# A change to a kernel

A Trainium2 kernel in Tile. Each change is traced through the code before it is run; then its result is given, and at the end why.

## The inputs

From the reference program:

~~~python
kernel_name = 'mk_cond_seq_d4_seqx_r4_2796f5'
~~~

The reference program's inputs, by name, type and shape:

~~~text
x: float32 [4, 512, 288]
cond_1152: float32 [4, 288]
L0_cond_w_adaln: float32 [288, 1728]
L0_cond_b_adaln: float32 [1728]
L0_cond_w_qkv: float32 [288, 864]
L0_cond_b_qkv: float32 [864]
L0_cond_w_proj: float32 [288, 288]
L0_cond_b_proj: float32 [288]
L0_cond_w_gate: float32 [288, 4]
L0_cond_w1: float32 [4, 288, 1152]
L0_cond_b1: float32 [4, 1152]
L0_cond_w2: float32 [4, 1152, 288]
L0_cond_b2: float32 [4, 288]
L1_cond_W_qkv: float32 [288, 864]
L1_cond_b_qkv: float32 [864]
L1_cond_W_proj: float32 [288, 288]
L1_cond_b_proj: float32 [288]
L1_cond_W_fc1: float32 [288, 1152]
L1_cond_b_fc1: float32 [1152]
L1_cond_W_fc2: float32 [1152, 288]
L1_cond_b_fc2: float32 [288]
L1_cond_W_ada: float32 [288, 1728]
L1_cond_b_ada: float32 [1728]
L2_cond_qkv_w: float32 [288, 864]
L2_cond_qkv_b: float32 [864]
L2_cond_proj_w: float32 [288, 288]
L2_cond_proj_b: float32 [288]
L2_cond_fc1_w: float32 [288, 1152]
L2_cond_fc1_b: float32 [1152]
L2_cond_fc2_w: float32 [1152, 288]
L2_cond_fc2_b: float32 [288]
L2_cond_ada_w: float32 [288, 1728]
L2_cond_ada_b: float32 [1728]
L3_cond_qkv_w: float32 [288, 864]
L3_cond_qkv_b: float32 [864]
L3_cond_out_w: float32 [288, 288]
L3_cond_out_b: float32 [288]
L3_cond_w1: float32 [288, 1152]
L3_cond_b1: float32 [1152]
L3_cond_w2: float32 [1152, 288]
L3_cond_b2: float32 [288]
L3_cond_ada_w: float32 [288, 1728]
L3_cond_ada_b: float32 [1728]
~~~

## The kernel

This version passes the check below. Parts that the changes do not touch are left out, as marked.

~~~python
from contextlib import ExitStack
import numpy as np
import concourse.bass as bass
import concourse.tile as tile
from concourse import mybir
from concourse._compat import with_exitstack
from concourse.masks import make_identity
F32 = mybir.dt.float32
AF = mybir.ActivationFunctionType
ALU = mybir.AluOpType
AX = mybir.AxisListType
B, S, C = 4, 512, 288
NH, HD = 16, 18
NE = 4
FF = 4 * C
P = 128
KP = 96
NK = C // KP
HP = 32
HG = P // HP
NG = NH // HG
NT = B * S // P
TB = S // P
NF = FF // P
NL = 4
EPS = 1e-6
ONE = HD
SCALE = HD**-0.5
OVER_HEADS = 2
KF = 2
RC = C - KF * P
NR = 3
CX = KF * P + NR * RC
HO = HD + 1
UQ = 2 * HG * HO
NQ = NG * UQ
NQB = -(-NQ // P)
LEAD = 6
N_UNITS = B * NG
N_STEPS = N_UNITS * TB
ATT_GAPS = 2 * (LEAD + N_STEPS + 1)
MLP_GAPS = 2 * NF
# ... lines 43 to 49 stand in the diff
@with_exitstack
def tile_dit_blocks(ctx: ExitStack, tc: tile.TileContext, x_in, cond_t, sel_den, sel_b, w_gate, layers, out):
    nc = tc.nc
    const = ctx.enter_context(tc.tile_pool(name="const", bufs=1))
    wpool = ctx.enter_context(tc.tile_pool(name="wpool", bufs=1))
    work = ctx.enter_context(tc.tile_pool(name="work", bufs=2))
    small = ctx.enter_context(tc.tile_pool(name="small", bufs=2))
    psum = ctx.enter_context(tc.tile_pool(name="psum", bufs=1, space=bass.MemoryType.PSUM))
    dram = ctx.enter_context(tc.tile_pool(name="dram", bufs=2, space=bass.MemoryType.DRAM))
    ctx.enter_context(tc.manual_schedule())
    banks = psum.tile([P, 8, 512], F32, name="banks")
    n_layers = len(layers)
    flow = {"now": 0, "turn": 0, "others": (6, 7), "credit": 0.0, "rate": 0.0}
    chain, beside = [], []
    ready = {}
    products, lanes, loads, spreads = [], [], [], []
    open_product, open_lane, open_load, open_spread = [], [], [], []
    WAIT = "wait"
    BANK = "bank"
    def mark(key, delay=1):
        ready[key] = flow["now"] + delay
    def other():
        flow["turn"] += 1
        free = flow["others"]
        return banks[:, free[flow["turn"] % len(free)], :]
    def task(where, due, reads, gen):
        where.append((due, reads, gen))
        where.sort(key=lambda item: item[0])
    def take(where, late_only):
        for i, (due, reads, gen) in enumerate(where):
            if late_only and due > flow["now"]:
                return None
            if all(ready.get(key, 1 << 30) <= flow["now"] for key in reads):
                return where.pop(i)
        return None
    def fill(where, started, us):
        while True:
            if not started:
                item = take(where, us <= 0)
                if item is None:
                    return
                started.append(item)
            if us <= 0 and started[0][0] > flow["now"]:
# ... lines 93 to 95 left out
            except StopIteration:
                started.pop()
                continue
            if took is WAIT:
                return
            us -= took
    def gap(us):
        flow["now"] += 1
        before = flow["turn"]
        wanted = any(item[1] for item in chain)
        fill(products, open_product, 0.0 if wanted else us)
        used = flow["turn"] != before or bool(open_product)
        fill(lanes, open_lane, 0.7)
        fill(loads, open_load, 1000.0)
        fill(spreads, open_spread, 1000.0)
        if chain or beside:
            close()
            follow(used)
    def follow(used):
        flow["credit"] = min(flow["credit"] + flow["rate"], 3.0)
        bank = [not used]
        def piece(item):
# ... lines 118 to 122 left out
            if cost is None:
                (chain if item in chain else beside).remove(item)
                return False
            if cost is BANK:
                item[1] = True
                return piece(item)
            if cost is WAIT:
                return False
            flow["credit"] -= cost
# ... lines 132 to 135 left out
        for item in list(beside):
            while flow["credit"] > 0 and piece(item):
                pass
        for item in list(chain):
            while flow["credit"] > 0 and piece(item):
                pass
    def rebase(start):
        for key in ready:
            ready[key] += start - flow["now"]
        flow["now"] = start
    def close():
        while open_product:
            if next(open_product[0][2], None) is None:
                open_product.pop()
    silu_c = const.tile([P, KF + 1, B], F32, name="silu_c")
    nc.sync.dma_start(silu_c[:, :KF, :], cond_t[: KF * P, :].rearrange("(k p) b -> p k b", p=P))
    nc.sync.dma_start(silu_c[:RC, KF, :], cond_t[KF * P :, :])
# ... lines 153 to 157 left out
    ones = const.tile([P, P], F32, name="ones")
    nc.gpsimd.memset(ones, 1.0)
# ... lines 160 to 162 left out
    spreads_of = [const.tile([P, 2, S], F32, name=f"qk{i}") for i in range(4)]
# ... lines 164 to 169 left out
    nc.scalar.activation(silu_c[:RC, KF], silu_c[:RC, KF], AF.Silu)
    w_att = {l: {} for l in range(n_layers)}
    def load_attention(l):
        w, t = layers[l], w_att[l]
        wqk = wpool.tile([P, NK, NQ + C], F32, tag="wqk", name=f"wqk{l}")
        if l == OVER_HEADS:
# ... lines 176 to 178 left out
        else:
            src = w["wqk"].rearrange("(k p) s (h d) -> p k s h d", p=KP, d=HP)
            bias = w["bqk"].rearrange("(o j d) s g -> o s g j d", o=1, d=HP)
            t["wqk"] = wqk[:, :, :NQ]
            wv = t["wv"] = wqk[:, :, NQ:]
            for g in range(NG):
                for s in range(2):
                    at = slice(g * UQ + s * HG * HO, g * UQ + (s + 1) * HG * HO)
# ... lines 187 to 191 left out
                    nc.sync.dma_start(
                        wqk[KP : KP + 1, NK - 1, at].rearrange("p (j d) -> p j d", d=HO), bias[:, s, g, :, :HO]
# ... lines 194 to 199 left out
    def load_projection(l):
# ... lines 201 to 203 left out
        if l == OVER_HEADS:
# ... lines 205 to 217 left out
    w_mlp = {}
# ... lines 219 to 224 left out
    def load_mlp(l, e):
# ... lines 226 to 228 left out
        for i in range(NF // 3):
            full = wpool.tile([P, KF, f], F32, tag="w1", bufs=4, name=f"w1_{l}_{e}_{i}")
# ... lines 231 to 235 left out
            w2 = wpool.tile([P, 3, C], F32, tag="w2", bufs=4, name=f"w2_{l}_{e}_{i}")
            nc.sync.dma_start(w2, w["w2"][e, cols, :].rearrange("(n p) c -> p n c", p=P))
            t["w2"].append(w2)
            if i == 1:
                t["b1"] = wpool.tile([P, NF], F32, tag="b1", bufs=2, name=f"b1_{l}_{e}")
                nc.sync.dma_start(t["b1"], w["b1"][e])
                t["b2"] = wpool.tile([P, C], F32, tag="b2", bufs=1, name=f"b2_{l}_{e}")
# ... lines 243 to 245 left out
    mods, gates, rows_of, w_mod = {}, {}, {}, {}
# ... lines 247 to 254 left out
        at = slice(kinds.start * C, kinds.stop * C)
# ... lines 256 to 291 left out
    def modulation(l, half, kinds=range(3)):
# ... lines 293 to 319 left out
    def gating(l, half):
        row = rows_of[l, half]
        gate = gates[l, half] = wpool.tile([P, B, C], F32, tag=f"gate{half}", name=f"gate_{l}_{half}")
        at = slice(2 * HP, 2 * HP + B)
# ... lines 324 to 340 left out
    xh, ht = {}, {}
    held = []
    def norm(l, half, b):
# ... lines 344 to 367 left out
        for t in range(TB):
            to = xh[key][:, t, :C]
# ... lines 370 to 396 left out
    def chunks(l, half, b):
        key = (l, half, b)
        mod = mods[l, half]
        if half == 0:
            ht[key] = work.tile([P, NK, S], F32, tag="ht", bufs=2, name=f"ht_{l}_{half}_{b}")
        else:
            ht[key] = work.tile([P, NK, S], F32, tag="hm", bufs=4, name=f"ht_{l}_{half}_{b}")
        for k in range(NK):
# ... lines 405 to 408 left out
            to = other()
# ... lines 410 to 419 left out
    def add_gated(t0, n, pp, gate, name):
        b = t0 // TB
        upd = work.tile([P, 2, C], F32, tag="upd", bufs=2, name=f"upd_{name}")
        nc.vector.tensor_tensor(upd[:, :n, :], pp, gate[:, b : b + 1, :].to_broadcast([P, n, C]), ALU.mult)
        nc.gpsimd.tensor_tensor(x[:, t0 : t0 + n, :], x[:, t0 : t0 + n, :], upd[:, :n, :], ALU.add)
    def heads(va):
        return va[:, :, : NH * HO].rearrange("p t (h d) -> p t h d", d=HO)
    def attention(l, start):
# ... lines 428 to 475 left out
        def spread(u):
            b, g = divmod(u, NG)
            t = qk[u] = spreads_of[u % 4]
            for j in range(HG):
                for s in range(2):
                    at = g * UQ + (s * HG + j) * HO
                    end = at + HO
                    to = j * HP
                    while at < end:
                        m, r = divmod(at, P)
                        n = min(end - at, P - r)
                        nc.sync.dma_start(t[to : to + n, s, :], packed[b, m][r : r + n, :])
                        at, to = at + n, to + n
# ... lines 489 to 492 left out
        def score(to, u, c, of, j):
            r = slice(j * HP, (j + 1) * HP)
            nc.tensor.matmul(to, qk[u][r, of, c * P : (c + 1) * P], qk[u][r, 1 - of, :], start=True, stop=True)
        def max_bank():
            ring[0] = (ring[0] + 1) % 3
            return banks[:, ring[0], :]
        def only_maxima(step):
            u, c = divmod(step + LEAD, TB)
            pm = []
            for j in range(HG):
                ring[0] = (ring[0] + 1) % 5
                pm.append(banks[:, ring[0], :])
# ... lines 505 to 509 left out
        def only_weights(step):
            u, c = divmod(step, TB)
            pairs = [banks[:, 3:5, :], banks[:, 0:2, :]]
            for j in range(HG):
                score(pairs[j // 2][:, j % 2, :], u, c, 1, j)
            for i in range(2):
                e = work.tile([P, 2, S], F32, tag="ex", bufs=4, name=f"ex_{l}_{step}_{i}")
                nc.scalar.activation(e, pairs[i], AF.Exp)
                ex[step, i] = e
            if c == TB - 1:
                mark(("qk free", l, u), 0)
        def scores(step, half):
# ... lines 522 to 527 left out
            if weights:
# ... lines 529 to 531 left out
                e = work.tile([P, 2, S], F32, tag="ex", bufs=4, name=f"ex_{l}_{step}_{half}")
                nc.scalar.activation(e, WEIGHTS, AF.Exp)
                ex[step, 1 - half] = e
                if half == 1 and wc == TB - 1:
                    mark(("qk free", l, wu), 0)
# ... lines 537 to 542 left out
        def set_maxima(u):
            pm = other()
            for c in range(TB):
                nc.tensor.transpose(pm[:HG, c * P : (c + 1) * P], mxs[u % 2][:, c], ident)
            t = work.tile([P, S], F32, tag="qc", bufs=3, name=f"maxima_{l}_{u}")
            nc.scalar.copy(t[:HG, :], pm[:HG, :])
            for j in range(HG):
                nc.sync.dma_start(qk[u][j * HP + ONE : j * HP + ONE + 1, 0, :], t[j : j + 1, :])
            yield 0.5
        def sum_values(step):
# ... lines 553 to 556 left out
            for j in range(HG):
                at = (g * HG + j) * HO
                nc.tensor.matmul(
                    SUMS[j * HP : (j + 1) * HP, :], vas[0][:, c, at : at + HP], ex[step, j // 2][:, j % 2, :],
                    start=c == 0, stop=c == TB - 1,
                )
            if g == NG - 1:
                mark(("values free", l, b, c), 0)
            if c == TB - 1:
                done[u] = work.tile([P, S], F32, tag="ot", bufs=7, name=f"ot_{l}_{u}")
                nc.scalar.copy(done[u], SUMS)
                mark(("sums", l, u))
        def denominators(u):
            pd = other()
# ... lines 571 to 576 left out
            rec[u] = work.tile([P, TB, HG, HP], F32, tag="rows", bufs=1, name=f"rec_{l}_{u}")
            nc.gpsimd.tensor_copy(rec[u], r1.to_broadcast([P, TB, HG, HP]))
            mark(("reciprocals", l, u), 2)
            yield 0.5
        def normalise(u):
            pd = other()
# ... lines 583 to 589 left out
        def project(b, t):
            pp = other()[:, :C]
# ... lines 592 to 597 left out
            add_gated(b * TB + t, 1, pp.unsqueeze(1), gates[l, 0], f"a_{l}_{b}_{t}")
# ... lines 599 to 601 left out
        def steps(inside=None, tail=None):
            flow["others"] = (6, 7)
            for step in range(-LEAD, N_STEPS + 1):
                if tail is not None and step == N_STEPS - LEAD:
                    tail()
                if step < 0:
                    only_maxima(step)
                    gap(1.5)
                    gap(1.5)
                elif step + LEAD >= N_STEPS:
# ... lines 612 to 614 left out
                    gap(PACE[0])
                    gap(PACE[1])
                else:
                    scores(step, 0)
                    sum_values(step - 1)
                    if inside is not None and step == inside[0]:
                        now = flow["now"]
                        close()
                        flow["others"] = (7,)
                        inside[1]()
                        close()
                        flow["others"] = (6, 7)
                        rebase(now)
                    gap(PACE[0])
                    scores(step, 1)
                    gap(PACE[1])
            close()
        def ring_of(b, m):
            m, b = (m - 2, b) if m >= 2 else (m - 2 + NQB, b - 1)
            if b < 0:
                return None
            return b * NG + min(NG - 1, ((m + 1) * P - 1) // UQ)
        prev = l - 1
        idle = [] if l == 0 else [("over heads", prev)] if prev == OVER_HEADS else [("values free", prev, B - 1, TB - 1)]
        task(lanes, at_step(-LEAD) - 20, idle, constants())
        if l > 0:
            task(loads, at_step(-LEAD) - 20, [("first products", prev, B - 1), ("all spread", prev)], load_attention(l))
            task(loads, at_step(-LEAD) - 20, [("x", prev, 1, B - 1)], load_projection(l))
        task(lanes, at_step(-LEAD) - 20, [("loaded", l)], scale_queries(l))
        for b in range(B):
            s0 = b * NG * TB
# ... lines 646 to 651 stand in the diff
                task(products, at_step(s0 + t - 1), [("ht", l, 0, b), ("weights", l), free], values(b, t))
                task(
                    products, at_step(last if b + 1 == B else last + (7 if l == 0 else 11) + t),
                    [("outputs", l, b * NG + g) for g in range(NG)] + [("gate", l, 0), ("projection", l)], project(b, t),
                )
            for m in range(NQB):
                free = [("spread", l, ring_of(b, m))] if ring_of(b, m) is not None else idle
                due = at_step(s0 + (m * P // UQ) * TB - LEAD - (3 if m else 4))
                task(products, due, [("ht", l, 0, b), ("weights", l)] + free, queries_keys(b, m))
            for g in range(NG):
                u, s = b * NG + g, s0 + g * TB
                free = [("qk free", l, u - 4)] if u >= 4 else idle
                blocks = range(g * UQ // P, -(-(g + 1) * UQ // P))
                task(
                    spreads, at_step(s - LEAD - 2), [("packed", l, b, m) for m in blocks] + free + ["cleared"], spread(u)
                )
                task(products, at_step(s + TB - LEAD + 1), [("maxima", l, u)], set_maxima(u))
                task(products, at_step(s + TB + 3), [("sums", l, u)], denominators(u))
                task(products, at_step(s + TB + 5), [("reciprocals", l, u)], normalise(u))
        return steps
# ... lines 672 to 684 stand in the diff
                    to, h[:n, k, t * P : (t + 1) * P], w["wqkv"][:n, k, s * C : (s + 1) * C],
                    start=k == 0, stop=k == NK - 1,
                )
            if s == 1:
                qkv[i] = spreads_of[i % 4].rearrange("p s f -> p (s f)")[:, : 2 * C].rearrange(
                    "p (s h d) -> p s h d", s=2, d=HD
                )
            if s:
                nc.scalar.activation(
                    qkv[i][:, s - 1].rearrange("p h d -> p (h d)"), to, AF.Copy, scale=SCALE if s == 1 else 1.0
                )
        def weigh(i, g):
            hs = slice(g * GH, (g + 1) * GH)
            if g == 0:
                sc[i] = work.tile([P, NH, NH], F32, tag="hs", bufs=3, name=f"hs_{l}_{i}")
# ... lines 700 to 706 stand in the diff
            nc.vector.tensor_reduce(sc[i][:, hs, :], prod, AX.X, ALU.add)
        def shift(i):
            top = small.tile([P, NH, 1], F32, tag="ht1", name=f"ht1_{l}_{i}")
            nc.vector.tensor_reduce(top, sc[i], AX.X, ALU.max)
            nc.vector.tensor_tensor(sc[i], sc[i], top.to_broadcast([P, NH, NH]), ALU.subtract)
        def weighted(i, g):
            hs = slice(g * GH, (g + 1) * GH)
            prod = work.tile([P, GH, HD, NH], F32, tag="ex", bufs=4, name=f"pv_{l}_{i}_{g}")
            nc.gpsimd.tensor_tensor(
                prod,
                sc[i][:, hs, :].unsqueeze(2).to_broadcast([P, GH, HD, NH]),
                qkv[i][:, 1].rearrange("p h d -> p d h").unsqueeze(1).to_broadcast([P, GH, HD, NH]),
                ALU.mult,
            )
            pv[i, g] = prod
        def summed(i, g):
            hs = slice(g * GH, (g + 1) * GH)
            if g == 0:
                o[i] = work.tile([P, NH, HD], F32, tag="ho", bufs=2, name=f"ho_{l}_{i}")
            nc.vector.tensor_reduce(o[i][:, hs, :], pv.pop((i, g)), AX.X, ALU.add)
        def finish(i):
            b, t = tiles[i]
            if t == 0:
                scratch[b] = dram.tile([NH, S, HD], F32, tag="scratch", name=f"scratch_{l}_{b}")
            den = small.tile([P, NH, 1], F32, tag="hd1", name=f"hd1_{l}_{i}")
            nc.vector.tensor_reduce(den, sc[i], AX.X, ALU.add)
            nc.vector.reciprocal(den, den)
            nc.gpsimd.tensor_tensor(o[i], o[i], den.to_broadcast([P, NH, HD]), ALU.mult)
            nc.sync.dma_start(scratch[b][:, t * P : (t + 1) * P, :].rearrange("h t d -> t h d"), o[i])
        def read(b):
            rows = work.tile([P, TB, C + 1], F32, tag="rows", bufs=1, name=f"rows_{l}_{b}")
# ... lines 738 to 743 left out
        def turned(b, k):
            if k == 0:
                rt[b] = work.tile([P, NK, S], F32, tag="ht", bufs=2, name=f"rt_{l}_{b}")
            n = KP + (1 if k == NK - 1 else 0)
            to = other()
            for t in range(TB):
                nc.tensor.transpose(to[:n, t * P : (t + 1) * P], xh["rows", b][:, t, k * KP : k * KP + n], ident)
            nc.scalar.copy(rt[b][:n, k, :], to[:n, :])
        def project(b, t):
            pp = other()[:, :C]
# ... lines 754 to 758 left out
            upd = work.tile([P, 2, C], F32, tag="upd", bufs=2, name=f"upd_a_{l}_{b}_{t}")
            nc.scalar.copy(upd[:, 0, :], pp)
            nc.gpsimd.tensor_tensor(upd[:, 0, :], upd[:, 0, :], gates[l, 0][:, b, :], ALU.mult)
            nc.gpsimd.tensor_tensor(x[:, b * TB + t, :], x[:, b * TB + t, :], upd[:, 0, :], ALU.add)
        def until(*keys):
            while any(ready.get(key, 1 << 30) > flow["now"] for key in keys):
                yield WAIT
        def turn_normed(half, b):
            yield from until(("mod", l, half), ("xh", l, half, b))
            turn = chunks(l, half, b)
            for k in range(NK):
                yield BANK
                next(turn)
                yield -0.9
        def before(b):
            yield from until(("x", l, 0, b))
            if b >= 2:
                yield from until(("first products", l, b - 2))
            yield from norm(l, 0, b)
            yield from turn_normed(0, b)
        def after(b):
# ... lines 780 to 783 left out
                yield WAIT
            yield from until(("gate", l, 0), ("projection", l))
            for k in range(NK):
                yield BANK
                turned(b, k)
                yield -0.9
            for t in range(TB):
                yield BANK
                project(b, t)
                yield -1.5
            mark(("x", l, 1, b), 0)
            yield 0.0
            yield from norm(l, 1, b)
            yield from turn_normed(1, b)
        def stream():
# ... lines 799 to 805 stand in the diff
            yield from until(("values free", l - 1, B - 1, TB - 1))
            del ready["cleared"]
            for i in range(n + 2):
                for g in range(4):
# ... lines 810 to 826 stand in the diff
                        for j in (i - 1, i):
                            nc.scalar.activation(sc[j], sc[j], AF.Exp)
                    yield 1.0
                if i % TB == 0 and 2 <= i // TB + 1 < B:
                    beside.append([before(i // TB + 1), False])
                for g in range(4):
                    if i >= 2:
                        summed(i - 2, g)
                    if 1 <= i <= n:
                        weighted(i - 1, g)
                    yield 1.4 if i >= 2 else 0.0
                if i >= 2:
                    finish(i - 2)
                    if (i - 2) % TB == TB - 1:
                        beside.append([after((i - 2) // TB), False])
# ... lines 842 to 847 left out
    ROWS = N_BLOCKS * BT
# ... lines 849 to 858 left out
    count_up = const.tile([P, N_BLOCKS], F32, name="count_up")
    firsts = const.tile([P, N_BLOCKS], F32, name="firsts")
    seen, opened, beyond, tail = (const.tile([P, NE], F32, name=n) for n in ("seen", "opened", "beyond", "tail"))
    n_open = const.tile([P, 1], F32, name="n_open")
    expert_of = const.tile([P, N_BLOCKS], F32, name="expert_of")
    early = const.tile([P, N_BLOCKS], F32, name="early")
    lists = [const.tile([1, N_BLOCKS], mybir.dt.int32, name=f"list{i}") for i in range(2)]
# ... lines 866 to 869 left out
    def order_after(inst, others):
        for o in others:
# ... lines 872 to 880 left out
    def expert_constants():
# ... lines 882 to 892 left out
        for t, step in ((steps_of, BT), (count_up, 1), (firsts, BT)):
# ... lines 894 to 900 left out
    def clear_memory():
        zeros = work.tile([P, NK * S], F32, tag="hm", bufs=4, name="zeros")
        nc.gpsimd.memset(zeros, 0.0)
        for name, mem in (("x_mem", x_mem), ("y_mem", y_mem)):
            flat = mem.rearrange("r c -> (r c)").rearrange("(p f) -> p f", p=P)
            n = ROWS * C // P
            for at in range(0, n, NK * S):
                m = min(NK * S, n - at)
# ... lines 909 to 912 left out
    def logits(b):
        key = (0, 1, b)
        h = work.tile([P, NK, S], F32, tag="hm", bufs=4, name=f"hl_{b}")
        for k in range(KF + 1):
            n = P if k < KF else RC
            to = other()
            for t in range(TB):
                nc.tensor.transpose(to[:n, t * P : (t + 1) * P], xh[key][:, t, k * P : k * P + n], ident)
            nc.scalar.copy(h[:n, k, :], to[:n, :])
            yield 0.5
        pl = other()
        for k in range(KF + 1):
            n = P if k < KF else RC
# ... lines 926 to 928 left out
        lt = work.tile([P, S], F32, tag="qc", bufs=3, name=f"lt_{b}")[:NE, :]
        nc.scalar.copy(lt, pl[:NE, :])
        yield 0.86
        pl = other()
# ... lines 933 to 937 left out
    def tiny(shape, tag):
        n = int(np.prod(shape))
        if tag not in arena_at:
            n = max(n, NE * N_BLOCKS) if tag.startswith("taken") else n
            if arena_used[0] + n > arena_used[1]:
                arenas.append(
                    work.tile([P, NH, NH], F32, tag="hs", bufs=3, name=f"arena{len(arenas)}").rearrange("p a b -> p (a b)")
                )
                arena_used[:] = [0, NH * NH]
# ... lines 947 to 953 left out
        sizes = dict(zip(dims, shape))
        return t.rearrange(f"p ({' '.join(dims)}) -> p {' '.join(dims)}", **sizes)
    def choose(b):
        l = lg[:, b * TB : (b + 1) * TB, :]
        shape = [P, TB, NE, NE]
        more, same = tiny(shape[1:], "taken"), tiny(shape[1:], "taken2")
        theirs, mine = l.unsqueeze(2).to_broadcast(shape), l.unsqueeze(3).to_broadcast(shape)
# ... lines 961 to 963 left out
        nc.vector.tensor_tensor(same, same, lower.unsqueeze(1).to_broadcast(shape), ALU.mult)
# ... lines 965 to 978 left out
    def count_before(b):
        before_me = tiny([P], "before_me")
        both = blocks["both", b].rearrange("p t e -> p (t e)")
        pc = other()
        n = TB * NE
        nc.tensor.matmul(pc[:, :n], before_me, both, start=True, stop=False)
        for k in range(1, TB):
            nc.tensor.matmul(pc[:, k * NE : n], ones, both[:, : n - k * NE], start=False, stop=k == TB - 1)
        nc.tensor.matmul(pc[:, n : 2 * n], ones, both, start=True, stop=True)
# ... lines 988 to 991 left out
    def place(b):
        counts = blocks.pop(("counts", b))
        ts = slice(b * TB, (b + 1) * TB)
        V = nc.vector
        def by_tile(t):
            return t.unsqueeze(1).to_broadcast([P, TB, NE])
        total, new, first, end = (tiny([NE], n) for n in ("total", "new", "first", "end"))
# ... lines 999 to 1015 left out
        at, open_at = tiny([TB, NE], "at"), tiny([TB, NE], "open_at")
# ... lines 1017 to 1022 left out
        sel, of = tiny([2, TB, NE], "sel"), tiny([2, TB], "of")
# ... lines 1024 to 1096 left out
    def listing(last):
# ... lines 1098 to 1103 left out
        def square(name):
            return work.tile([P, 2, C], F32, tag="upd", bufs=2, name=f"{name}_{last}")[one].rearrange(
# ... lines 1106 to 1111 left out
        here, pos, sq = row("here"), row("pos"), square("sq")
# ... lines 1113 to 1174 left out
    def load_third(n):
# ... lines 1176 to 1179 left out
        w1 = wpool.tile([P, KF, f], F32, tag="w1", bufs=4, name=f"w1_b{i}_{j}")
        nc.sync.dma_start(w1, w["w1"][e, : KF * P, cols].rearrange("o (k p) f -> p (o k) f", p=P))
        if j == 0:
            rest = load_rest(w["w1"][e, KF * P :, :], f"b{i}")
            b1 = wpool.tile([P, NF], F32, tag="b1", bufs=2, name=f"b1_b{i}")
            nc.sync.dma_start(b1, w["b1"][e].rearrange("o p f -> p (o f)"))
            thirds[i] = (rest, b1)
        w2 = wpool.tile([P, 3, C], F32, tag="w2", bufs=4, name=f"w2_b{i}_{j}")
# ... lines 1188 to 1191 left out
    def load_b2(i):
        b2 = wpool.tile([P, C], F32, tag="b2", name=f"b2_b{i}")
# ... lines 1194 to 1196 left out
    def turn_block(i):
# ... lines 1198 to 1202 left out
        to = other()
# ... lines 1204 to 1208 left out
        to = other()
# ... lines 1210 to 1215 left out
    def expert_block(i):
        PY, UP = 0, 2
        US = 0.5
# ... lines 1219 to 1221 left out
        def up(g, fs):
            wait_for(("third", 3 * i + g))
            rest, b1 = thirds[i][:2]
            w1 = thirds[i, g][0]
            for j in range(3):
                for k in range(KF):
                    nc.tensor.matmul(
                        banks[:, UP + j, :BT], w1[:, k, j * P : (j + 1) * P], hx[i][:, k, :], start=k == 0, stop=False
                    )
                gap(US)
            for j in range(3):
                r = slice(j * RC, (j + 1) * RC)
                nc.tensor.matmul(banks[:, UP + j, :BT], rest[r, g, :], hx[i][r, KF, :], start=False, stop=True)
            if g == 2:
                mark(("block read", i), 0)
            hid = []
            for j, f in enumerate(fs):
                t = work.tile([P, S], F32, tag="ot", bufs=7, name=f"hid_b{i}_{f}")[:, :BT]
                nc.scalar.activation(t, banks[:, UP + j, :BT], AF.Gelu_apprx_tanh, bias=b1[:, f : f + 1])
                hid.append(t)
            return hid
        def down(g, fs, hid):
            w2 = thirds[i, g][1]
            for j, f in enumerate(fs):
                for t in range(2):
                    nc.tensor.matmul(
                        banks[:, PY + t, :C], hid[j][:, t * P : (t + 1) * P], w2[:, j, :], start=f == 0, stop=f == NF - 1
                    )
                if f < NF - 1:
                    gap(US)
            mark(("third free", 3 * i + g), 0)
            if g == 2:
                y = blocks["y", i] = work.tile([P, 2, C], F32, tag="upd", bufs=2, name=f"y_b{i}")
                nc.vector.tensor_tensor(
                    y, banks[:, PY : PY + 2, :C], blocks.pop(("b2", i)).unsqueeze(1).to_broadcast([P, 2, C]), ALU.add
                )
                mark(("block out", i))
                gap(US)
        wait_for(("turned", i))
        for g, fs in enumerate(TRIOS):
            hid = up(g, fs)
            if pending_down:
                pending_down.pop()()
            pending_down.append(lambda g=g, fs=fs, hid=hid: down(g, fs, hid))
    def store_block(i):
        d = nc.sync.dma_start(
            y_mem[bass.ds(block_at[i][0] * BT, BT), :].rearrange("(p t) c -> p t c", t=2), blocks.pop(("y", i))
        )
        unordered(d, "y_mem", stores[-1:])
        stores.append(d)
        mark(("stored", i), 6)
        yield 0.0
    def gather(b):
        for h in range(2):
            room = work.tile([P, NK, S], F32, tag="hm", bufs=4, name=f"outs_{b}_{h}").rearrange("p k s -> p (k s)")
# ... lines 1277 to 1288 left out
    def combine(b):
        for h in range(2):
            y = blocks.pop(("outs", b, h))
# ... lines 1292 to 1299 left out
            nc.gpsimd.tensor_tensor(
                y[:, :, 0, :], y[:, :, 0, :], gates[0, 1][:, b : b + 1, :].to_broadcast([P, 2, C]), ALU.mult
# ... lines 1302 to 1305 left out
    def experts(base, start):
        task(lanes, base + 6, [], expert_constants())
        task(loads, base + 10, [("x", 0, 0, B - 1)], clear_memory())
        for b in range(B):
            due = base + 2 * (LEAD + (b + 1) * NG * TB + 14)
            easy = 80 if b < B - 1 else 0
            task(products, due - 12, [("mod", 0, 1)] + ([("xh", 0, 1, b - 1)] if b else []), token_modulation(b))
            task(lanes, due, [("x", 0, 1, b), ("token mod", b)] + ([("scattered", b - 1)] if b else []), norm(0, 1, b))
            task(products, due + 4, [("xh", 0, 1, b)], logits(b))
            task(lanes, due + easy + 8, [("logits", b), "expert constants"], choose(b))
            task(products, due + 10, [("chosen", b)], count_before(b))
# ... lines 1317 to 1321 left out
            end = start + DONE[b] * MLP_GAPS
            task(lanes, end + 8, [("stored", DONE[b] - 1)], gather(b))
            task(lanes, end + 18, [("outs", b), ("shares", b), ("gate", 0, 1)], combine(b))
        for i in range(N_BLOCKS):
            at = start + i * MLP_GAPS
            keys = [("list", int(i >= EARLY)), ("scattered", B - 1 if i >= EARLY else HALF)]
            if i:
                keys.append(("block", i - 1))
            if i >= 2:
                keys.append(("block read", i - 2))
# ... lines 1332 to 1334 left out
            task(loads, at - MLP_GAPS, keys, load())
            task(products, at - 6, [("tokens", i)], turn_block(i))
            task(loads, at + 2, [("block", i)] + ([("block out", i - 1)] if i else []), load_b2(i))
            task(loads, at + MLP_GAPS + 4, [("block out", i)], store_block(i))
            for j in range(3):
                n = 3 * i + j
                keys = [("block", i)]
                if n:
                    keys.append(("third", n - 1))
                if n >= 4:
                    keys.append(("third free", n - 4))
                task(loads, at + 6 * j - MLP_GAPS, keys, load_third(n))
    pending_down = []
    def mlp(l, e, b, groups, hook=None, home="ot"):
        h, w, gate = ht[l, 1, b], w_mlp[l, e], gates[l, 1]
        func = AF.Gelu if l == 2 else AF.Gelu_apprx_tanh
        US = 0.5
        def up(fs):
            for j, f in enumerate(fs):
                full = w["w1"][f // 3][0]
                for k in range(KF):
                    nc.tensor.matmul(
                        banks[:, 4 + j, :], full[:, k, (f % 3) * P : (f % 3 + 1) * P], h[:, k, :],
                        start=k == 0, stop=False,
                    )
                gap(US)
            hid = []
            for j, f in enumerate(fs):
                r = slice((f % 3) * RC, (f % 3 + 1) * RC)
                nc.tensor.matmul(banks[:, 4 + j, :], w["w1"][f // 3][1][r, :], h[r, KF, :], start=False, stop=True)
            if home == "hm":
                room = work.tile([P, NK, S], F32, tag="hm", bufs=4, name=f"hid_{l}_{e}_{b}_{fs[0]}")
            for j, f in enumerate(fs):
                if home == "hm":
                    t = room[:, j, :]
                else:
                    t = work.tile([P, S], F32, tag="ot", bufs=7, name=f"hid_{l}_{e}_{b}_{f}")
                nc.scalar.activation(t, banks[:, 4 + j, :], func, bias=w["b1"][:, f : f + 1])
                hid.append(t)
            return hid
        def down(fs, hid):
            if fs[0] == 0:
                for t in range(TB):
                    r = slice(t * HP, t * HP + 1)
                    nc.tensor.matmul(banks[:, t, :C], ones[r, :], w["b2"][r, :], start=True, stop=False)
            for f, hf in zip(fs, hid):
                for t in range(TB):
                    nc.tensor.matmul(
                        banks[:, t, :C], hf[:, t * P : (t + 1) * P], w["w2"][f // 3][:, f % 3, :],
                        start=False, stop=f == NF - 1,
                    )
                if f < NF - 1:
                    gap(US)
            if hook is not None and fs[-1] % 3 == 2:
                hook(fs[-1] // 3)
            if fs[-1] == NF - 1:
                for i in range(TB // 2):
                    t0 = b * TB + 2 * i
                    add_gated(t0, 2, banks[:, 2 * i : 2 * i + 2, :C], gate, f"m_{l}_{e}_{b}_{i}")
                    if l == n_layers - 1:
                        nc.sync.dma_start(
                            out[t0 * P : (t0 + 2) * P, :].rearrange("(t p) c -> p t c", p=P), x[:, t0 : t0 + 2, :]
                        )
                mark(("x", l + 1, 0, b))
                gap(US)
        for fs in groups:
            hid = up(fs)
# ... lines 1402 to 1414 stand in the diff
            x[:, b * TB : (b + 1) * TB, :], x_in[b * S : (b + 1) * S, :].rearrange("(t p) c -> p t c", p=P)
        )
        mark(("x", 0, 0, b), 0)
        if b == 0:
            list(load_attention(0))
            for kind in range(3):
                nc.sync.dma_start(selb[kind * HP : kind * HP + B], sel_b)
            load_modulation(0, 0, range(2, 3))
    list(load_projection(0))
    nc.sync.dma_start(wg[:, :KF, :], w_gate[: KF * P, :].rearrange("(k p) e -> p k e", p=P))
    nc.sync.dma_start(wg[:RC, KF, :], w_gate[KF * P :, :])
    steps = {}
    for l in range(n_layers):
        if l == OVER_HEADS:
            base = starts["mlp", l - 1]
            first = base - 70
        else:
            base = starts["attention", l]
            first = base - 60 if l else -100
            steps[l] = attention(l, base)
        if l == 0:
            task(products, -100, [], modulation(l, 0, range(2)))
            task(products, base, [("mod", l, 0)], gate_product(l, 0))
        else:
            task(products, first, [("ada", l, 0, 3), ("gate", l - 1, 0)], modulation(l, 0))
        before = [("x", l - 1, 1, B - 1)] if l else []
        task(products, base + 20, [("gate row", l, 0)] + before, gating(l, 0))
        before = [("gate", l - 1, 1)] if l else []
        if l == 1:
            before.append(("token mod", B - 1))
        task(products, base + 40, [("ada", l, 1, 3)] + before, modulation(l, 1))
        before = [("x", l, 0, B - 1)] if l else []
        task(products, base + 60, [("gate row", l, 1)] + before, gating(l, 1))
        if l == OVER_HEADS:
            due = starts["attention", l - 1] + 2 * (LEAD + N_STEPS - 14)
            task(lanes, due, [("x", l, 0, 0), ("first MLP", l - 1)], norm(l, 0, 0))
            task(products, due + 6, [("xh", l, 0, 0), ("mod", l, 0), ("first products", l - 1, B - 2)], chunks(l, 0, 0))
            task(loads, base - 40, [("first products", l - 1, B - 1), ("all spread", l - 1)], load_attention(l))
            task(loads, base, [("x", l - 1, 1, B - 1)], load_projection(l))
            continue
        if l == 0:
            experts(base, starts["mlp", 0])
            continue
        for b in range(B):
            due = base + 2 * (LEAD + (b + 1) * NG * TB + 24)
            if l == OVER_HEADS - 1 and b == 0:
                due = base + 2 * (LEAD + NG * TB + 12)
            later = [("first MLP", l)] if l == OVER_HEADS - 1 and b else []
            task(lanes, due, [("x", l, 1, b)] + later, norm(l, 1, b))
            task(products, due + 4, [("xh", l, 1, b), ("mod", l, 1)], chunks(l, 1, b))
        task(loads, base, [("mlp", l - 1)], load_mlp(l, 0))
    flow["now"] = -1
    list(clear())
    while ready.get(("ht", 0, 0, 0), 1 << 30) > flow["now"]:
        gap(0.5)
    rebase(starts["attention", 0] - 12)
    for _ in range(12):
        gap(1.0)
    def lead_attention(l, **more):
        rebase(starts["attention", l])
        steps[l](**more)
        assert flow["now"] == starts["mlp", l]
        flow["others"] = (7,)
    def flush(l):
        while pending_down:
            pending_down.pop()()
        close()
        mark(("mlp", l), 0)
    def loader(l, e):
        tiles = load_mlp(l, e)
        next(tiles)
        return lambda i: next(tiles, None)
    lead_attention(0)
    flow["others"] = (5, 6, 7)
    for i in range(N_BLOCKS):
        expert_block(i)
    flush(0)
    def first_mlp():
        assert ready[("ht", 1, 1, 0)] <= flow["now"]
        mlp(1, 0, 0, TRIOS, home="hm")
        while pending_down:
            pending_down.pop()()
        mark(("first MLP", 1), 0)
    def begin_chain():
        flow["others"] = (2, 7)
        flow["rate"] = 1.0
# ... lines 1501 to 1513 stand in the diff
    for b in range(B):
        mlp(3, 0, b, TRIOS)
    flush(3)
    assert not products and not lanes and not loads and not spreads
_NAMES = [
    dict(qkv="L0_cond_{}_qkv", proj="L0_cond_{}_proj", ada="L0_cond_{}_adaln", fc1="L0_cond_{}1", fc2="L0_cond_{}2"),
    dict(qkv="L1_cond_{W}_qkv", proj="L1_cond_{W}_proj", ada="L1_cond_{W}_ada", fc1="L1_cond_{W}_fc1", fc2="L1_cond_{W}_fc2"),
    dict(qkv="L2_cond_qkv_{}", proj="L2_cond_proj_{}", ada="L2_cond_ada_{}", fc1="L2_cond_fc1_{}", fc2="L2_cond_fc2_{}"),
    dict(qkv="L3_cond_qkv_{}", proj="L3_cond_out_{}", ada="L3_cond_ada_{}", fc1="L3_cond_{}1", fc2="L3_cond_{}2"),
]
def _lay_out(inputs):
    def get(l, part, which):
        pattern = _NAMES[l][part]
        if "{W}" in pattern:
            return np.asarray(inputs[pattern.replace("{W}", "W" if which == "w" else "b")])
        return np.asarray(inputs[pattern.format(which)])
    arrays = {
        "x": np.asarray(inputs["x"]).reshape(B * S, C),
# ... lines 1532 to 1534 left out
    sel_den = np.zeros((HG, HP, HG, HP), np.float32)
# ... lines 1536 to 1542 left out
    for l in range(NL):
        w, bias = get(l, "qkv", "w"), get(l, "qkv", "b")
        e = NE if l == 0 else 1
        arrays.update({
            f"{l}_wada": get(l, "ada", "w"),
            f"{l}_bada": get(l, "ada", "b").reshape(1, 6 * C),
            f"{l}_w1": get(l, "fc1", "w").reshape(e, C, FF),
            f"{l}_b1": get(l, "fc1", "b").reshape(e, NF, P).transpose(0, 2, 1),
            f"{l}_w2": get(l, "fc2", "w").reshape(e, FF, C),
            f"{l}_b2": get(l, "fc2", "b").reshape(e, C),
        })
        if l == OVER_HEADS:
            arrays.update({
                f"{l}_wqkv": w,
                f"{l}_bqkv": bias.reshape(1, 3 * C),
                f"{l}_wp": get(l, "proj", "w"),
                f"{l}_bp": get(l, "proj", "b").reshape(1, C),
            })
            continue
        wqk = np.zeros((C, 2, NH, HP), np.float32)
        wqk[..., :HD] = w[:, : 2 * C].reshape(C, 2, NH, HD)
        bqk = np.zeros((2, NH, HP), np.float32)
        bqk[..., :HD] = bias[: 2 * C].reshape(2, NH, HD)
        bqk[1, :, ONE] = -1.0
        wp = np.zeros((NH, HP, C), np.float32)
        wp[:, :HD, :] = get(l, "proj", "w").reshape(NH, HD, C)
        wp[0, ONE, :] = get(l, "proj", "b")
        arrays.update({
            f"{l}_wqk": wqk.reshape(C, 2, NH * HP),
            f"{l}_bqk": bqk.reshape(2, NG, P).transpose(2, 0, 1),
            f"{l}_wv": w[:, 2 * C :],
            f"{l}_bv": bias[2 * C :].reshape(1, C),
            f"{l}_wp": wp.reshape(NH * HP, C),
# ... lines 1576 to 1584 left out
def kernel(**inputs):
# ... lines 1586 to 1593 left out
    out = nc.dram_tensor("out_x", (B * S, C), F32, kind="ExternalOutput").ap()
# ... lines 1595 to 1597 left out
    return r.results[0]["out_x"].reshape(B, S, C)
~~~

## The check

Each version is built for the chip and then run in the instruction-level simulator with its race detector on. The run must end, and the outputs must be finite and agree with the reference within bounds. A version can fail by a data race, a semaphore race, a deadlock, NaN or inf, wrong values, a read of memory that it has not written, or a refusal by the build. The simulator fills memory that was never written with NaN and refuses most reads of bytes that still belong to an earlier tile. Tile gives a tile its slot at its first write; tiles of one tag take their slots in the order in which the code first writes them, while other ready work may be reordered; a deadlock over slots is found when the kernel is built.

## Change 1, to the kernel above

~~~diff
--- before.py
+++ after.py
@@ -43,7 +43,7 @@
 BT = 2 * P
 N_BLOCKS = 2 * B * S // BT + NE - 1
 INSIDE = 48
-RATE = 2.1
+RATE = 1.1
 EARLY = 4
 TRIOS = [[0, 1, 2], [3, 4, 5], [6, 7, 8]]
 DUOS = [[0, 1], [2, 3], [4, 5], [6, 7], [8]]
@@ -646,6 +646,8 @@
             last = s0 + NG * TB
             task(lanes, at_step(s0 - LEAD - 6), [("x", l, 0, b)] + ([("scattered", B - 1)] if l == 1 else []), norm(l, 0, b))
             free = [("first products", l, b - 2)] if b >= 2 else []
+            if prev == OVER_HEADS and b < 2:
+                free = [[("first products", prev, B - 1), ("x", prev, 1, B - 2)], [("x", prev, 1, B - 1), ("first products", l, 0)]][b]
             task(products, at_step(s0 - LEAD - 4), [("xh", l, 0, b), ("mod", l, 0)] + free, chunks(l, 0, b))
             for t in range(TB):
                 free = ("va", l) if b == 0 else ("values free", l, b - 1, t)
@@ -672,13 +674,13 @@
     def attention_over_heads(l):
         w = w_att[l]
         GH = 4
-        QUERIES = banks[:, 6, :]
+        QUERIES = [banks[:, 6, :], banks[:, 5, :]]
         qkv, sc, pv, o, scratch, rt = {}, {}, {}, {}, {}, {}
         tiles = [(b, t) for b in range(B) for t in range(TB)]
         def kept(i, s):
             b, t = tiles[i]
             h = ht[l, 0, b]
-            to = QUERIES[:, :C] if s == 0 else other()[:, :C]
+            to = QUERIES[i % 2][:, :C] if s == 0 else other()[:, :C]
             for k in range(NK):
                 n = KP + (1 if k == NK - 1 else 0)
                 nc.tensor.matmul(
@@ -700,7 +702,7 @@
             prod = work.tile([P, GH, NH, HD], F32, tag="va", bufs=1, name=f"pq_{l}_{i}_{g}")
             nc.vector.tensor_tensor(
                 prod,
-                QUERIES[:, :C].rearrange("p (h d) -> p h d", d=HD)[:, hs, :].unsqueeze(2).to_broadcast([P, GH, NH, HD]),
+                QUERIES[i % 2][:, :C].rearrange("p (h d) -> p h d", d=HD)[:, hs, :].unsqueeze(2).to_broadcast([P, GH, NH, HD]),
                 qkv[i][:, 0].unsqueeze(1).to_broadcast([P, GH, NH, HD]),
                 ALU.mult,
             )
@@ -799,7 +801,8 @@
             n = len(tiles)
             yield from until(("loaded", l), ("ht", l, 0, 0))
             for s in (1, 2, 0):
-                yield BANK
+                if s:
+                    yield BANK
                 kept(0, s)
                 yield -1.5
             beside.append([before(1), False])
@@ -810,17 +813,14 @@
                     if i < n:
                         weigh(i, g)
                         yield 2.8
-                        if g in (1, 2) and i + 1 < n:
+                        if g > 0 and i + 1 < n:
                             yield from until(("ht", l, 0, (i + 1) // TB))
-                            yield BANK
-                            kept(i + 1, g)
+                            if g < 3:
+                                yield BANK
+                            kept(i + 1, g % 3)
                             yield -1.5
                 if i < n:
                     shift(i)
-                    if i + 1 < n:
-                        yield BANK
-                        kept(i + 1, 0)
-                        yield -1.5
                     if i % TB == TB - 2:
                         mark(("first products", l, i // TB), 1)
                     if i % 2:
@@ -1402,13 +1402,62 @@
             if pending_down:
                 pending_down.pop()()
             pending_down.append(lambda fs=fs, hid=hid: down(fs, hid))
+    def half_mlp(l, b, half, hook=None):
+        h, w, gate = ht[l, 1, b], w_mlp[l, 0], gates[l, 1]
+        func = AF.Gelu if l == 2 else AF.Gelu_apprx_tanh
+        PY, UP = 0, 2
+        US = 0.3
+        s = slice(half * BT, (half + 1) * BT)
+        def up(fs):
+            for j, f in enumerate(fs):
+                full = w["w1"][f // 3][0]
+                for k in range(KF):
+                    nc.tensor.matmul(
+                        banks[:, UP + j, :BT], full[:, k, (f % 3) * P : (f % 3 + 1) * P], h[:, k, s],
+                        start=k == 0, stop=False,
+                    )
+                gap(US)
+            for j, f in enumerate(fs):
+                r = slice((f % 3) * RC, (f % 3 + 1) * RC)
+                nc.tensor.matmul(banks[:, UP + j, :BT], w["w1"][f // 3][1][r, :], h[r, KF, s], start=False, stop=True)
+            hid = []
+            for j, f in enumerate(fs):
+                t = work.tile([P, S], F32, tag="ot", bufs=7, name=f"hid_{l}_{b}_{half}_{f}")[:, :BT]
+                nc.scalar.activation(t, banks[:, UP + j, :BT], func, bias=w["b1"][:, f : f + 1])
+                hid.append(t)
+            return hid
+        def down(fs, hid):
+            if fs[0] == 0:
+                for t in range(2):
+                    r = slice(t * HP, t * HP + 1)
+                    nc.tensor.matmul(banks[:, PY + t, :C], ones[r, :], w["b2"][r, :], start=True, stop=False)
+            for f, hf in zip(fs, hid):
+                for t in range(2):
+                    nc.tensor.matmul(
+                        banks[:, PY + t, :C], hf[:, t * P : (t + 1) * P], w["w2"][f // 3][:, f % 3, :],
+                        start=False, stop=f == NF - 1,
+                    )
+                if f < NF - 1:
+                    gap(US)
+                if hook is not None and f % 3 == 2:
+                    hook(f // 3)
+            if fs[-1] == NF - 1:
+                add_gated(b * TB + 2 * half, 2, banks[:, PY : PY + 2, :C], gate, f"m_{l}_{b}_{half}")
+                if half == 1:
+                    mark(("x", l + 1, 0, b))
+                gap(US)
+        for fs in DUOS:
+            hid = up(fs)
+            if pending_down:
+                pending_down.pop()()
+            pending_down.append(lambda fs=fs, hid=hid: down(fs, hid))
     starts, pos = {}, 200
     for l in range(n_layers):
         if l != OVER_HEADS:
             starts["attention", l] = pos
             pos += ATT_GAPS
         starts["mlp", l] = pos
-        pos += MLP_GAPS * (N_BLOCKS if l == 0 else B)
+        pos += MLP_GAPS * {0: N_BLOCKS, 1: 2 * (B - 1), 2: 2 * B}.get(l, B)
     load_modulation(0, 0, range(2))
     for b in range(B):
         nc.sync.dma_start(
@@ -1501,13 +1550,16 @@
         chain.append([attention_over_heads(OVER_HEADS), False])
     lead_attention(1, inside=(INSIDE, first_mlp), tail=begin_chain)
     flow["rate"] = RATE
+    flow["others"] = (4, 7)
     for b in range(1, B):
-        mlp(1, 0, b, DUOS, hook=loader(2, 0) if b == B - 1 else None)
+        for half in range(2):
+            half_mlp(1, b, half, hook=loader(2, 0) if (b, half) == (B - 1, 1) else None)
     flush(1)
     for b in range(B):
         while ready.get(("ht", 2, 1, b), 1 << 30) > flow["now"]:
             gap(0.5)
-        mlp(2, 0, b, DUOS)
+        for half in range(2):
+            half_mlp(2, b, half)
     flush(2)
     assert not chain and not beside
     lead_attention(3)
~~~

### Trace

1. Hunks in order.
 - `RATE` goes from 2.1 to 1.1: credit per gap for the layer 2 attention chain.
 - For `prev == OVER_HEADS`, b 0 and 1 (layer 3): extra ready keys before `chunks(3,0,b)`, tag "ht", bufs 2.
 - `QUERIES` becomes banks 6 and 5, indexed `i % 2`, in `kept` and `weigh`.
 - `stream`: no `BANK` for s == 0; `kept(i+1, 0)` moves from after `shift` to g == 3.
 - New `half_mlp`: banks 0-1 (PY), 2-3 (UP), tag "ot", 256 tokens per call.
 - `starts`: 6 blocks of gaps for layer 1, 8 for layer 2.
 - Driver: `flow["others"] = (4, 7)`, two halves per b, loader at (3, 1).

2. PSUM map after `lead_attention(1)`. PY is 0-1. DUOS have at most two members, so UP + j is 2 or 3. `other()` gives 4 or 7, and QUERIES 6 or 5. All eight banks have one role each. Layer 3 returns to the old roles: `steps` sets `(6, 7)` before its first gap, and `lead_attention` then sets `(7,)`. `assert not chain and not beside` stands before `lead_attention(3)`, so no piece of the chain crosses into it.

3. Does bank 5 collide with attention of layer 1 in the tail, where the chain already runs? `SUMS` is defined in left-out lines, but banks 0-4 serve maxima and weights and 2, 6, 7 serve `other()`, so bank 5 is the likely accumulator. `kept(0, s)` uses only bank 6 and `other()`. The first bank 5 write is `kept(1, 0)`, after `until(("values free", l - 1, B - 1, TB - 1))`, marked in the last `sum_values`. The c == 3 copy `nc.scalar.copy(done[u], SUMS)` is emitted in that same call. The start=True matmul is therefore emitted later, and the framework orders it behind the copy. No open accumulation is cleared, which matters because the Trainium skill (PSUM) says a first matmul clears the bits of the whole bank on the 32-partition quadrants its output touches.

4. `kept`/`weigh` by hand. i = 0: `kept(0,·)` fills bank 6. g = 0 weighs from 6; g = 1: `kept(1,1)`; g = 2: `kept(1,2)`; g = 3: weigh(0,3), then `kept(1,0)` into bank 5. i = 1: weigh reads bank 5, and g = 3 writes bank 6, whose last reader weigh(0,3) is already emitted. i = 14: `kept(15,0)` goes to bank 5. i = 15: `i + 1 < n` fails. `kept(i+1,1)` still comes before `kept(i+1,2)`, so `qkv[i+1]` exists. Slot `spreads_of[(i+1) % 4]` was last used by tile i-3, finished earlier. VectorE reads one QUERIES bank while TensorE writes the other, so no bank is shared at once.

5. The mark `("first products", l, i // TB)` at i % 4 == 2 must follow the last read of `ht` for that b. At i = 2, `kept(3,0)` now runs in g == 3, before `shift(2)` and before the mark. The order holds, and at i = 14 it also covers all weight reads before `load_attention(3)`.

6. A missing `BANK` for s == 0: could the piece disturb an open product? `gap` calls `close()` before `follow` when a chain exists, and QUERIES is not in `others` during the chain. No bank from `other()` is taken by this piece, so the claim is not needed.

7. `half_mlp` indices. s is 0:256 or 256:512 of S = 512. UP output is 256 fp32, 1 KiB, in one bank; PY output is 288 fp32, 1152 bytes, in one bank. hid is `[:, :BT]`, and t*P reaches 256. Rows `t * HP` are 0 and 32, rows the earlier code also used in `b2`. Contraction partitions of `w1[...][1][r, :]` and `h[r, KF, s]` match. The output update is x tiles b*4 + 2*half and the next one, so b = 3, half = 1 gives 14, 15. `add_gated` computes `t0 // TB` = b.

8. Accumulation order. up(DUO n+1) is emitted before down(DUO n). UP banks are read by the activations of n before n+1 writes them, in emission order. At a half boundary: up([0,1]) of the new half, down([8]) of the old half with `add_gated` reading banks 0-1, then down([0,1]) with start=True. The bank 0-1 groups never interleave with another group in the same bank.

9. Tag "ot", 7 slots: 2 hid plus 2 pending gives 4. Leftover `done` tiles of layer 1, b = 3, are up to 4. Are 8 live possible? The second hid pair comes after 4 gaps. The last sums are marked with delay 1; denominators can run in the first tail gap, reciprocals are ready two gaps later, which is MLP gap 1, and the projections are already late, so they drain even when us is used up. The chain asks for a bank no sooner than before, because its credit grows more slowly. Bodies of `normalise` and `project` are partly left out; the printed timing does not show an overrun.

10. Gap counts. Each half: 9 gaps in up, 8 plus 1 in down, 18 = `MLP_GAPS`. Layer 1 has 6 halves, matching `2 * (B - 1)`; layer 2 has 8. `lead_attention(3)` rebases, so its assertion depends only on its own steps. Credit over both layers: 126 * 2.1 = 264.6 before, 252 * 1.1 = 277.2 now, so the chain keeps pace and the `while ready.get(("ht", 2, 1, b)...` loop covers the rest.

11. Weight loader. Created at (3,1), its first `next` takes the fourth w1/w2 slot. Hook fires at f = 2, 5, 8. At f = 2, up([2,3]) and all third 0 w2 reads are emitted, so the old third 0 can be released. The single-slot "b2" is loaded at i == 1; its old readers, `fs[0] == 0` of half 1, came earlier. At f = 5, up([6,7]) is out, so third 1 is free. The f = 8 call finds the generator ended or at its tail, and `next(tiles, None)` is safe. All three thirds are therefore requested before layer 2's first MLP.

12. Tag "hm", 4 slots: ht_1_1_1..3 and ht_2_1_0 make 4. By the end of layer 1's MLP the chain has about 119 units, against 113 before, so slot pressure is nearly unchanged.

13. Layer 3 "ht": do the new keys form a cycle? `("first products", 2, 3)` and `("x", 2, 1, 2)` come from the chain and `after(2)`. The b = 1 keys are `("x", 2, 1, 3)` and `("first products", 3, 0)`. At b = 0 at most rt_3 and ht_3_0_0 live; at b = 1 rt_3 is finished. `queries_keys(0, m)` is due at latest near step 3 and `chunks(3,0,1)` near step 6, so the key arrives in time. The wait loops now add more gaps, so `norm(3,0,·)` may start earlier relative to `after(3)`. Its slot handling is in left-out lines. The printed keys depend only on earlier work, so no cycle appears.

14. Weighing. No printed line breaks order, bounds or slots. The riskiest new access is the bank 5 write of `kept(1, 0)`, closed by the `until(("values free", ...))` line. The remaining doubt is slot pressure in "ot" and in the norm tiles under the new gap timing. The forecast is a pass.

Verdict before the run: it passes the check (chance of passing: 77 in 100).

### Result

The version passed the check.

## Why change 1 passed

A near version deadlocked:

~~~text
DeadlockException: Deadlock detected!
Tile rt_2_3_10034 (needed by I-10039, InstTensorCopy from kernel.py::751) is waiting for a slot of tag 'ht' of pool 'work' (bufs=2); all of that tag's slots are held by ht_3_0_0_9589, ht_3_0_1_10005.
If the tiles on a line above must be live at the same time, raise bufs= for their tag or give some of them another tag.
  line 1645, in kernel: with tile.TileContext(nc) as tc:
~~~

From that version to this one:

~~~diff
--- before.py
+++ after.py
@@ -647,4 +647,6 @@
             task(lanes, at_step(s0 - LEAD - 6), [("x", l, 0, b)] + ([("scattered", B - 1)] if l == 1 else []), norm(l, 0, b))
             free = [("first products", l, b - 2)] if b >= 2 else []
+            if prev == OVER_HEADS and b < 2:
+                free = [[("first products", prev, B - 1), ("x", prev, 1, B - 2)], [("x", prev, 1, B - 1), ("first products", l, 0)]][b]
             task(products, at_step(s0 - LEAD - 4), [("xh", l, 0, b), ("mod", l, 0)] + free, chunks(l, 0, b))
             for t in range(TB):
~~~

The easiest break was the two-slot tag `"ht"` at the layer 2 to 3 handover. `take` hands out ready products before they are due. Without the new keys, `chunks(3,0,0)` and `chunks(3,0,1)` needed only their normed rows and `("mod", l, 0)`. Both could be emitted before `turned(3, 0)` first writes `rt_2_3`, for example in the loop that waits on `("ht", 2, 1, b)`.

The near version's message shows this. `rt_2_3_10034` waits while `ht_3_0_0_9589` and `ht_3_0_1_10005` hold both slots. Tile serves a tag in the code's first-write order. The two holders were evidently still waiting for later-emitted readers, likely layer 3's queries, keys and values.

The near version differs only by lacking `if prev == OVER_HEADS and b < 2:` and the line under it. For b = 0 the added line demands `("first products", prev, B - 1)` and `("x", prev, 1, B - 2)`, so `ht_2_0_3` and `rt_2_2` have had their last reads emitted. For b = 1 it demands `("x", prev, 1, B - 1)`, marked in `after(3)` once `project` has read `rt_2_3`. So `ht_3_0_0` and `rt_2_3` share the two slots, and `ht_3_0_1` comes later. The deciding rule is the checker's slot rule, seen in the message and code.

On a chip. No chip run of this version is shown, and a pass in the simulator leaves that open.

The trace in hindsight. The forecast was right. Step 13 decided it: it counts `rt_3` and `ht_3_0_0` at b = 0 and sees `rt_3` finished at b = 1. It asked only whether the new keys form a cycle, never what their absence allows, and step 14 names the bank 5 write as riskiest instead.

Step 13's "The wait loops now add more gaps" is unproved: step 10's 277.2 against 264.6 credit does not support it. Recounted and correct: 18 gaps per half, 126 and 252 gaps, 118.8 against 113.4.

Step 3's "likely accumulator" and the bodies behind steps 6, 9 and 13 rest on left-out lines. The pass settles, for the checker, the doubts on "ot", "hm" and the norm tiles.

To carry over. When a change retimes two phases that share a small-`bufs` tag and a scheduler may emit ready work early, list that tag's first writes across the handover. Check that the ready keys keep the next phase from taking every slot before the old phase's last tile.
